# A change to a kernel

A Trainium2 kernel in Tile. Each change is traced through the code before it is run; then its result is given, and at the end why.

## The kernel

This version passes the check below.

~~~python
from contextlib import ExitStack
import concourse.bass as bass
import concourse.tile as tile
from concourse import mybir
from concourse._compat import with_exitstack
from concourse.masks import make_identity
F32 = mybir.dt.float32
F16 = mybir.dt.float16
BF16 = mybir.dt.bfloat16
I32 = mybir.dt.int32
U16 = mybir.dt.uint16
AF = mybir.ActivationFunctionType
ALU = mybir.AluOpType
AX = mybir.AxisListType
NEG_SLOPE = 0.2
EPS_DEN = 1e-16
EPS_LN = 1e-5
NO_EDGE = -1e30
def kernel_body(tc: tile.TileContext, *args):
    with ExitStack() as ctx:
        flags = ctx.enter_context(tc.tile_pool(name="flags", bufs=1))
        ctx.enter_context(tc.manual_schedule())
        flag = flags.tile([1, 1], I32, name="flag")
        again = gat_pass(tc, flag, *args)
        with tc.If(again != 0):
            gat_pass(tc, None, *args)
@with_exitstack
def gat_pass(
    ctx: ExitStack,
    tc: tile.TileContext,
    flag,
    x: bass.AP,
    src: bass.AP,
    dst: bass.AP,
    w1: bass.AP,
    a_src1: bass.AP,
    a_dst1: bass.AP,
    b1: bass.AP,
    w2: bass.AP,
    a_src2: bass.AP,
    a_dst2: bass.AP,
    b2: bass.AP,
    out: bass.AP,
):
    nc = tc.nc
    P = 128
    N, D = x.shape
    H = a_src1.shape[0]
    E = src.shape[0]
    NT = N // P
    DC = D // P
    HALF = D // 2
    EC = E // P
    EH = EC // 2
    HK = DC // 2
    HN = N // 2
    L, R = slice(0, HALF), slice(HALF, D)
    assert N == NT * P and NT == 4 and D == DC * P and E == EC * P and EC == 2 * EH and EH <= P
    assert N <= 512 and HALF <= 512 and DC == 2 * HK
    const = ctx.enter_context(tc.tile_pool(name="const", bufs=1))
    keep = ctx.enter_context(tc.tile_pool(name="keep", bufs=1))
    wpool = ctx.enter_context(tc.tile_pool(name="weights", bufs=1))
    hpool = ctx.enter_context(tc.tile_pool(name="hpool", bufs=2))
    small = ctx.enter_context(tc.tile_pool(name="small", bufs=4))
    qpool = ctx.enter_context(tc.tile_pool(name="qpool", bufs=4))
    counting = ExitStack()
    ohp = counting.enter_context(tc.tile_pool(name="onehot", bufs=1))
    mm = ctx.enter_context(tc.tile_pool(name="mm", bufs=5, space=bass.MemoryType.PSUM))
    tr = ctx.enter_context(tc.tile_pool(name="tr", bufs=2, space=bass.MemoryType.PSUM))
    bc = ctx.enter_context(tc.tile_pool(name="bc", bufs=1, space=bass.MemoryType.PSUM))
    def row_bcast(ap_row):
        return bass.AP(tensor=ap_row.tensor, offset=ap_row.offset, ap=[[0, P], [1, D]])
    idx_i = ohp.tile([EH, 2, 2, P], I32, name="idx_i")
    for j, v in enumerate((dst, src)):
        nc.sync.dma_start(idx_i[:, j], v.rearrange("(r c p) -> c r p", p=P, c=EH))
    def load_x():
        t_ = hpool.tile([P, NT, D], F32, name="hs")
        for t in range(NT):
            nc.sync.dma_start(t_[:, t, :], x[t * P:(t + 1) * P, :])
        return t_
    W1, W2, A = {}, {}, {}
    def load_w(W, h, slot, m):
        t1 = wpool.tile([P, HK, HALF], F32, name=f"{slot}t1")
        upper = m[:HK * P, :].rearrange("(k p) d -> p k d", p=P)
        nc.sync.dma_start(t1, upper[:, :, L])
        nc.gpsimd.dma_start(t1, upper[:, :, R], accum_op=ALU.add)
        W[h] = []
        for r in range(2):
            w = wpool.tile([P, HK, D], F32, name=f"{slot}{r}")
            for k in range(r * HK, (r + 1) * HK):
                nc.sync.dma_start(w[:, k - r * HK, :], m[k * P:(k + 1) * P, :])
            W[h].append(w)
        W[h].append(t1)
        def rest():
            nc.gpsimd.dma_start(W[h][0][:, :, R], m[HK * P:, R].rearrange("(k p) d -> p k d", p=P),
                                accum_op=ALU.add)
        return rest
    def load_w1(h, slot="w2"):
        return load_w(W1, h, slot, w1[:, h * D:(h + 1) * D])
    def load_w2(h, slot="w1"):
        return load_w(W2, h, slot, w2[h * D:(h + 1) * D, :])
    def load_a(h, a_s, a_d):
        A[h] = []
        for name, a in (("a_s", a_s), ("a_d", a_d)):
            v = wpool.tile([P, D], F32, name=name)
            nc.sync.dma_start(v, row_bcast(a))
            A[h].append(v)
    x_sb = hpool.tile([P, NT, D], F32, name="hs")
    W1[0] = [wpool.tile([P, HK, D], F32, name=f"w1{r}") for r in range(2)]
    nc.scalar.dma_start(x_sb[:, 2, :], x[2 * P:3 * P, :])
    for cols, tiles in ((L, (3,)), (R, (0, 1))):
        for r in range(2):
            nc.sync.dma_start(W1[0][r][:, :, cols],
                              w1[r * HK * P:(r + 1) * HK * P, cols].rearrange("(k p) d -> p k d", p=P))
        for t in tiles:
            nc.sync.dma_start(x_sb[:, t, :], x[t * P:(t + 1) * P, :])
    b1_rows = ohp.tile([H * DC, P], F32, name="b1_rows")
    nc.sync.dma_start(b1_rows, b1.rearrange("(j p) -> j p", p=P))
    load_a(0, a_src1[0], a_dst1[0])
    zeros = ohp.tile([P, 512], BF16, name="zeros")
    nc.vector.memset(zeros, 0.0)
    idle = bc.tile([P, 512], F32, name="bc")
    def keep_warm(n):
        for _ in range(n):
            nc.tensor.matmul(idle, zeros[:, :P], zeros, start=True, stop=True)
    keep_warm(9)
    nodes = ohp.tile([P, N], F16, name="nodes")
    nc.gpsimd.iota(nodes, pattern=[[1, N]], base=0, channel_multiplier=0,
                   allow_small_or_imprecise_dtypes=True)
    ident = const.tile([P, P], F32, name="ident")
    make_identity(nc, ident)
    eps_ln = const.tile([P, 1], F32, name="eps_ln")
    nc.vector.memset(eps_ln, EPS_LN)
    ones = const.tile([P, 1], F32, name="ones")
    nc.vector.memset(ones, 1.0)
    picks = const.tile([P, 2], F32, name="picks")
    for j in range(2):
        nc.vector.tensor_reduce(picks[:, j:j + 1], ident.rearrange("p (j k) -> p k j", k=32)[:, j, :], axis=AX.X,
                                op=ALU.add)
    far = const.tile([P, 1], F32, name="far")
    nc.vector.memset(far, -NO_EDGE)
    xT = keep.tile([P, DC, N], F32, name="xT")
    def turn_x(t):
        for ks in (range(4), range(4, DC)):
            ps = mm.tile([P, 512], F32, name="mm")
            for j, k in enumerate(ks):
                nc.tensor.transpose(ps[:, j * P:(j + 1) * P], x_sb[:, t, k * P:(k + 1) * P], ident)
            nc.scalar.copy(xT[:, ks.start:ks.stop, t * P:(t + 1) * P],
                           ps[:, :len(ks) * P].rearrange("p (k n) -> p k n", n=P))
    general = flag is None
    idx_f = ohp.tile([EH, 2, 2, P], F32, name="idx_f")
    if general:
        nc.vector.tensor_copy(idx_f, idx_i)
        idx = ohp.tile([P, 2, EC], F32, name="idx")
        psi = tr.tile([P, 512], F32, name="tr")
        for j in range(2):
            for r in range(2):
                nc.tensor.transpose(psi[:, (2 * j + r) * EH:(2 * j + r + 1) * EH], idx_f[:, j, r, :],
                                    ident[:EH, :EH])
        nc.vector.tensor_copy(idx, psi[:, :2 * EC].rearrange("p (j c) -> p j c", j=2))
    else:
        B, SLACK = 32, 10
        blocks = []
        for c in range(EC):
            m = (c + 0.5) * P * N / E
            b = int(m // B)
            lo, hi = b - (m - b * B < SLACK), b + ((b + 1) * B - m < SLACK)
            blocks.append(range(max(lo, 0), min(hi, N // B - 1) + 1))
        at = [0]
        for b in blocks:
            at.append(at[-1] + len(b))
        NB = at[EC]
        assert NB + EC <= 512 and max(map(len, blocks)) <= 2
        pick = ohp.tile([EH, NB], F32, name="pick")
        base = ohp.tile([P, NB], F32, name="base")
        lo = 0
        while lo < EC:
            hi, k = lo + 1, len(blocks[lo])
            while hi % EH and blocks[hi] == blocks[lo]:
                hi += 1
            copy = nc.vector.tensor_copy if lo < 5 * EC // 8 else nc.scalar.copy
            copy(pick[:, at[lo]:at[hi]].rearrange("p (c k) -> p c k", k=k),
                 ident[:EH, lo % EH:(hi - 1) % EH + 1].unsqueeze(2).to_broadcast([EH, hi - lo, k]))
            for j, b in enumerate(blocks[lo]):
                nc.gpsimd.memset(base[:, at[lo]:at[hi]].rearrange("p (c k) -> p c k", k=k)[:, :, j], float(b * B))
            lo = hi
        nc.vector.tensor_copy(idx_f, idx_i)
        turn_x(2)
        psi = tr.tile([P, 512], F32, name="tr")
        for r in range(2):
            cols = slice(at[r * EH], at[(r + 1) * EH])
            nc.tensor.matmul(psi[:, cols], idx_f[:, 0, r, :], pick[:, cols], start=True, stop=True)
        for r in range(2):
            nc.tensor.transpose(psi[:, NB + r * EH:NB + (r + 1) * EH], idx_f[:, 1, r, :], ident[:EH, :EH])
        rel = ohp.tile([P, NB], F16, name="rel")
        nc.vector.tensor_tensor(rel, psi[:, :NB], base, op=ALU.subtract)
        idx = ohp.tile([P, EC], F32, name="idx")
        nc.vector.tensor_copy(idx, psi[:, NB:NB + EC])
    cnt = keep.tile([P, NT, N], F32, name="cnt")
    absent = keep.tile([P, NT, N], BF16, name="absent")
    xS = keep.tile([P, 3, HK, HN], F32, name="xS")
    scr = keep.tile([P, D], BF16, name="scr")
    V = keep.tile([P, DC, 2], F32, name="V")
    al2 = keep.tile([P, 2, NT], F32, name="al2")
    own2 = keep.tile([P, NT], F32, name="own2")
    def left(aT, s):
        a11, a12 = aT[:, :HK, :HN], aT[:, HK:, :HN]
        a21, a22 = aT[:, :HK, HN:], aT[:, HK:, HN:]
        tt = nc.vector.tensor_tensor
        return dict(P1=a11, P2=a12, P3=s[:, 2], P4=a22, P5=s[:, 0], P6=s[:, 1], P7=a21), [
            lambda: tt(s[:, 0], a21, a22, op=ALU.subtract),
            lambda: tt(s[:, 1], s[:, 0], a11, op=ALU.subtract),
            lambda: tt(a21, a11, a21, op=ALU.subtract),
            lambda: tt(s[:, 2], a12, s[:, 1], op=ALU.add),
        ]
    def right(W_, slot):
        lo, hi, t1 = W_
        b11, t3, b21, b22 = lo[:, :, L], lo[:, :, R], hi[:, :, L], hi[:, :, R]
        t2, t4 = (wpool.tile([P, HK, HALF], F32, name=f"{slot}t{j}") for j in (2, 4))
        tt = nc.vector.tensor_tensor
        return dict(P1=b11, P2=b21, P3=b22, P4=t4, P5=t1, P6=t2, P7=t3), [
            lambda: tt(t2, t1, b22, op=ALU.add),
            lambda: tt(t4, t2, b21, op=ALU.add),
        ]
    def product(ps, A_, B_, p, i, start, between=None):
        for k in range(HK):
            if between and k == HK - 1:
                between()
            nc.tensor.matmul(ps[:, :HALF], A_[p][:, k, i * P:(i + 1) * P], B_[p][:, k, :],
                             start=start and k == 0, stop=k == HK - 1, skip_group_check=True)
    HS, AL, BC = {}, {}, {}
    def new_alpha(h):
        AL[h] = (small.tile([P, NT], F32, name="al_s"), small.tile([P, NT], F32, name="al_d"))
    def half_logits(h, t):
        return [lambda al=al, a=a, sign=sign: nc.vector.scalar_tensor_tensor(
            scr, HS[h][:, t, :], sign, a, op0=ALU.mult, op1=ALU.mult, accum_out=al[:, t:t + 1])
            for al, a, sign in zip(AL[h], A[h], (1.0, -1.0))]
    def logits(h, feats, t):
        for al, a, sign in zip(AL[h], A[h], (1.0, -1.0)):
            nc.vector.scalar_tensor_tensor(scr, feats[:, t, :], sign, a, op0=ALU.mult,
                                           op1=ALU.mult, accum_out=al[:, t:t + 1])
    def projection(h, XA, B_):
        HS[h] = hs = hpool.tile([P, NT, D], F32, name="hs")
        new_alpha(h)
        bank = {}
        tt = nc.vector.tensor_tensor
        def pair(p, i, start, empty):
            def multiply():
                if start:
                    bank[i] = mm.tile([P, 512], F32, name="mm")
                product(bank[i], XA, B_, p, i, start)
            return multiply, lambda: empty(i, bank[i][:, :HALF])
        steps = [
            ("P1", True, lambda i, ps: nc.scalar.copy(hs[:, 2 + i, L], ps)),
            ("P2", False, lambda i, ps: nc.scalar.copy(hs[:, i, L], ps)),
            ("P6", True, lambda i, ps: tt(hs[:, i, R], hs[:, 2 + i, L], ps, op=ALU.add)),
            ("P7", True, lambda i, ps: tt(hs[:, 2 + i, R], hs[:, i, R], ps, op=ALU.add)),
            ("P4", False, lambda i, ps: tt(hs[:, 2 + i, L], hs[:, i, R], ps, op=ALU.add)),
            ("P5", True, lambda i, ps: tt(hs[:, 2 + i, R], ps, hs[:, 2 + i, R], op=ALU.subtract)),
            ("P3", False, lambda i, ps: tt(hs[:, i, R], ps, hs[:, i, R], op=ALU.subtract)),
        ]
        return [pair(p, i, start, empty) for p, start, empty in steps for i in range(2)]
    def second(h, A_, B_):
        bank = {}
        def pair(p, i, start, acc, new):
            def multiply(between=None):
                if start:
                    bank[i] = mm.tile([P, 512], F32, name="mm")
                product(bank[i], A_, B_, p, i, start, between)
            def empty():
                a, ps = acc(i), bank[i][:, :HALF]
                if new and (h == 0 or h == H - 1 and p == "P1"):
                    nc.vector.tensor_scalar(a, ps, -1.0 if p == "P7" else 1.0, None, op0=ALU.mult)
                else:
                    nc.vector.tensor_tensor(a, a, ps, op=ALU.subtract if p == "P7" else ALU.add)
            return multiply, empty
        steps = [
            ("P1", True, lambda i: u2[:, i, :], True),
            ("P2", False, lambda i: h2[:, i, L], True),
            ("P6", True, lambda i: u2[:, i, :], False),
            ("P7", True, lambda i: h2[:, 2 + i, R], True),
            ("P4", False, lambda i: h2[:, 2 + i, L], True),
            ("P5", True, lambda i: h2[:, 2 + i, R], False),
            ("P3", False, lambda i: h2[:, i, R], True),
        ]
        return [pair(p, i, *rest) for p, *rest in steps for i in range(2)]
    load_w1(1, "w2")()
    sums1 = {name: wpool.tile([P, HK, HALF], F32, name=f"w2t{j}") for name, j in (("P6", 2), ("P4", 4))}
    for n, (r, cols) in enumerate(((0, L), (0, R), (1, R), (1, L))):
        part = w1[r * HK * P:(r + 1) * HK * P, D:2 * D][:, cols].rearrange("(k p) d -> p k d", p=P)
        for name in ("P6", "P4") if n < 3 else ("P4",):
            if n:
                nc.gpsimd.dma_start(sums1[name], part, accum_op=ALU.add)
            else:
                nc.sync.dma_start(sums1[name], part)
    b1T = const.tile([P, H * DC], F32, name="b1T")
    nb1T = const.tile([P, H * DC], F32, name="nb1T")
    def counted(t, ps):
        nc.scalar.copy(cnt[:, t, :], ps[:, :N])
        nc.scalar.activation(absent[:, t, :], ps[:, :N], AF.Relu, bias=far, scale=NO_EDGE)
    def whole_projection(h):
        HS[h] = hs = hpool.tile([P, NT, D], F32, name="hs")
        new_alpha(h)
        bank = {}
        def step(t, cols, r):
            def multiply():
                if r == 0:
                    bank[t, cols.start] = mm.tile([P, 512], F32, name="mm")
                ps = bank[t, cols.start][:, :HALF]
                for k in range(HK):
                    nc.tensor.matmul(ps, xT[:, r * HK + k, t * P:(t + 1) * P], W1[h][r][:, k, cols],
                                     start=r == 0 and k == 0, stop=r == 1 and k == HK - 1)
                if r == 1:
                    nc.scalar.copy(hs[:, t, cols], ps)
            return multiply
        groups = ((2, L), (3, L), (2, R), (3, R), (0, L), (0, R), (1, L), (1, R))
        return [step(t, cols, r) for t, cols in groups for r in range(2)]
    def spread(h):
        pool, name = (bc, "bc") if h else (tr, "tr")
        BC[h] = pool.tile([P, 512], F32, name=name)
        for t in range(NT):
            nc.tensor.transpose(BC[h][:, t * P:(t + 1) * P],
                                AL[h][0][:, t:t + 1].to_broadcast([P, P]), ident)
    def lift(h, t):
        q = qpool.tile([P, N], F32, name="q")
        nc.scalar.activation(q, BC[h][:, :N], AF.Identity, bias=AL[h][1][:, t:t + 1], scale=-1.0)
        return q
    def leak(q):
        nc.vector.scalar_tensor_tensor(q, q, NEG_SLOPE, q, op0=ALU.mult, op1=ALU.min)
    def rank(q, t):
        nmax = small.tile([P, 1], F32, name="nmax")
        nc.vector.tensor_tensor_reduce(out=q, in0=q, in1=absent[:, t, :], scale=1.0, scalar=-NO_EDGE,
                                       op0=ALU.add, op1=ALU.min, accum_out=nmax)
        nc.scalar.activation(q, q, AF.Exp, bias=nmax, scale=-1.0)
        return q
    def turn_b1():
        psb = mm.tile([P, 512], F32, name="mm")
        nc.tensor.transpose(psb[:, :H * DC], b1_rows, ident[:H * DC, :H * DC])
        nc.scalar.copy(b1T, psb[:, :H * DC])
        nc.scalar.activation(nb1T, psb[:, :H * DC], AF.Copy, scale=-1.0)
    XA, xsums = left(xT, xS)
    lo_, hi_, t1_ = W1[1]
    B1 = dict(P1=lo_[:, :, L], P2=hi_[:, :, L], P3=hi_[:, :, R], P5=t1_, P7=lo_[:, :, R], **sums1)
    items = whole_projection(0)
    again = None
    if not general:
        order = []
        for g in range(NT):
            rs = [[c for c in range(EC) if int((c + 0.5) * P * N / E) // B == b] for b in range(g * 4, g * 4 + 4)]
            while any(rs):
                order.append([r.pop(0) for r in rs if r])
        hits = {}
        for b in (b for bs in blocks for b in bs):
            hits[b] = hits.get(b, 0) + 1
        todo = dict(hits)
        cps, done = {}, 0
        od = ohp.tile([P, NB, B], BF16, name="odw", bufs=1)
        def destinations(lo, hi):
            lo, hi = at[lo], at[hi]
            nc.vector.tensor_tensor(od[:, lo:hi, :],
                                    rel[:, lo:hi].unsqueeze(2).to_broadcast([P, hi - lo, B]),
                                    nodes[:, :B].unsqueeze(1).to_broadcast([P, hi - lo, B]),
                                    op=ALU.is_equal)
        def inside():
            below = ohp.tile([P, NB], F16, name="below")
            nc.vector.tensor_scalar(below, rel, float(B), None, op0=ALU.is_lt)
            nc.vector.scalar_tensor_tensor(below, rel, 0.0, below, op0=ALU.is_ge, op1=ALU.mult, accum_out=found)
        def sources(wave):
            hot = {}
            for c in wave:
                hot[c] = ohp.tile([P, N], BF16, name="os", bufs=32)
                nc.vector.tensor_scalar(hot[c], nodes, idx[:, c:c + 1], None, op0=ALU.is_equal)
            return hot
        queues = [[] for _ in range(0, P, B)]
        def count(batch, hot, rest):
            nonlocal done
            for c, b in ((c, b) for wave in batch for c in wave for b in blocks[c]):
                queues[b * B % P // B].append((c, b, hot[c]))
            while any(queues) and (rest or all(queues) or sum(map(len, queues)) > 3):
                for c, b, h_ in [q_.pop(0) for q_ in queues if q_]:
                    t, r = b * B // P, b * B % P
                    if t not in cps:
                        pool, name = (bc, "bc") if t == 2 else (tr, "tr")
                        cps[t] = pool.tile([P, 512], F32, name=name)
                    nc.tensor.matmul(cps[t][r:r + B, :N], od[:, at[c] + b - blocks[c][0], :], h_,
                                     start=todo[b] == hits[b], stop=todo[b] == 1,
                                     tile_position=(0, r), skip_group_check=True)
                    todo[b] -= 1
            while done < NT and all(todo[b] == 0 for b in range(done * P // B, (done + 1) * P // B)):
                counted(done, cps[done])
                done += 1
        turns = {1: 3, 5: 0, 9: 1}
        keep_warm(1)
        found = const.tile([P, 1], F32, name="found")
        pst = bc.tile([P, 512], F32, name="bc")
        wholes = len(items)
        extra = {0: [inside], 2: xsums[:1], 4: [lambda: logits(0, HS[0], 2)],
                 5: [xsums[1], lambda: logits(0, HS[0], 3)], 6: [*xsums[2:], lambda: logits(0, HS[0], 0)],
                 7: [lambda: logits(0, HS[0], 1)]}
        BW = 4
        batches = [order[i:i + BW] for i in range(0, len(order), BW)]
        pos, ready, quarter = 0, 0, EC // NT
        for n, batch in enumerate(batches):
            while ready <= max(c for wave in batch for c in wave):
                destinations(ready, ready + quarter)
                ready += quarter
            if n == 3:
                nc.vector.tensor_scalar(flag, pst[:1, :1], -1.0, float(E), op0=ALU.mult, op1=ALU.add)
            hot = {c: o for wave in batch for c, o in sources(wave).items()}
            for f in extra.pop(n, []):
                f()
            want = min(((n + 1) * (wholes + 4) * BW + len(order) - 1) // len(order), wholes + 4)
            while pos < want:
                if pos == wholes:
                    pairs = projection(1, XA, B1)
                    items += [lambda p=p: (p[0](), p[1]()) for p in pairs[:4]]
                if pos in turns:
                    turn_x(turns[pos])
                items[pos]()
                pos += 1
            if n == 2:
                turn_b1()
            if n + 1 == len(batches):
                spread(0)
                q = [lift(0, t) for t in range(NT)]
                for t in range(NT - 1):
                    leak(q[t])
                for t in range(NT - 1):
                    rank(q[t], t)
            if n == 1:
                nc.tensor.matmul(pst[:1, :1], found, ones, start=True, stop=True)
            if n == 4:
                again = nc.values_load(flag[:1, :1], min_val=0, max_val=E)
            count(batch, hot, n + 1 == len(batches))
        assert not extra and pos == len(items) and done == NT
    else:
        for t in range(NT):
            ps = mm.tile([P, 512], F32, name="mm")
            for c in range(EC):
                o1 = ohp.tile([P, P], BF16, name="od", bufs=4)
                o2 = ohp.tile([P, N], BF16, name="os", bufs=32)
                nc.vector.tensor_scalar(o1, nodes[:, t * P:(t + 1) * P], idx[:, 0, c:c + 1], None,
                                        op0=ALU.is_equal)
                nc.vector.tensor_scalar(o2, nodes, idx[:, 1, c:c + 1], None, op0=ALU.is_equal)
                nc.tensor.matmul(ps[:, :N], o1, o2, start=c == 0, stop=c == EC - 1)
            counted(t, ps)
            turn_x(t)
        turn_b1()
        for f in items + xsums:
            f()
        for t in range(NT):
            logits(0, HS[0], t)
        pairs = projection(1, XA, B1)
        for m, e in pairs[:4]:
            m()
            e()
        spread(0)
        q = [lift(0, t) for t in range(NT)]
        for t in range(NT - 1):
            leak(q[t])
        for t in range(NT - 1):
            rank(q[t], t)
    counting.close()
    late = ctx.enter_context(tc.tile_pool(name="late", bufs=1))
    h2 = late.tile([P, NT, D], F32, name="h2")
    u2 = late.tile([P, 2, HALF], F32, name="u2")
    gT = late.tile([P, DC, N], F32, name="gT")
    gS = late.tile([P, 3, HK, HN], F32, name="gS")
    PT = late.tile([P, NT, N], F32, name="PT")
    pS = late.tile([P, 3, 2, HN], F32, name="pS")
    work = ctx.enter_context(tc.tile_pool(name="work", bufs=2))
    def weigh(q, t, scale=True):
        den = small.tile([P, 1], F32, name="den")
        nc.vector.scalar_tensor_tensor(q, q, 1.0, cnt[:, t, :], op0=ALU.mult, op1=ALU.mult,
                                       accum_out=den)
        rden = small.tile([P, 1], F32, name="rden")
        nc.vector.tensor_scalar(rden, den, EPS_DEN, None, op0=ALU.add)
        nc.vector.reciprocal(rden, rden)
        if scale:
            nc.vector.tensor_scalar(q, q, rden, None, op0=ALU.mult)
        return rden
    def turn(q, t):
        ps = tr.tile([P, 512], F32, name="tr")
        for s in range(NT):
            nc.tensor.transpose(ps[:, s * P:(s + 1) * P], q[:, s * P:(s + 1) * P], ident)
        nc.scalar.copy(PT[:, :, t * P:(t + 1) * P], ps[:, :N].rearrange("p (s d) -> p s d", d=P))
    parted = {}
    def turn_out(q, t):
        apart = work.tile([P, N], F32, name="nr").bitcast(U16)
        nc.scalar.copy(apart.rearrange("p (h n) -> p h n", h=2), q.bitcast(U16).rearrange("p (n h) -> p h n", h=2))
        parted[t] = work.tile([P, N], F32, name="zr", bufs=3).bitcast(U16)
        nc.sync.dma_start(parted[t].rearrange("p (j d) -> p j d", d=P), apart, transpose=True)
    def turn_in(t):
        nc.scalar.copy(PT.rearrange("p s n -> p (s n)").bitcast(U16).rearrange("p (s n h) -> p s n h", s=NT, h=2)[
            :, :, t * P:(t + 1) * P, :], parted.pop(t).rearrange("p (h s d) -> p s d h", h=2, s=NT))
    def elu(h, c, z, cols, name, spare=None):
        j = h * DC + c
        n = z.shape[-1]
        neg = work.tile([P, n], F32, name=f"n{name}")
        pos = work.tile([P, n], F32, name=f"z{name}", bufs=3 if name == "r" else 2) if spare is None else spare
        nc.scalar.activation(neg, z, AF.Relu, bias=nb1T[:, j:j + 1], scale=-1.0)
        nc.scalar.activation(pos, z, AF.Relu, bias=b1T[:, j:j + 1])
        nc.scalar.activation(neg, neg, AF.Exp, scale=-1.0)
        return lambda: nc.vector.scalar_tensor_tensor(gT[:, c, cols], neg, -1.0, pos, op0=ALU.add, op1=ALU.add)
    def aggregate(h, c):
        ps = mm.tile([P, 512], F32, name="mm")
        for s in range(NT):
            nc.tensor.matmul(ps[:, :N], HS[h][:, s, c * P:(c + 1) * P], PT[:, s, :],
                             start=(s == 0), stop=(s == NT - 1))
        return elu(h, c, ps[:, :N], slice(0, N), "r")
    near, far_ = slice(0, HN), slice(HN, N)
    def left_sums(h):
        hs = HS[h]
        a11, a12, a21, a22 = hs[:, :2, L], hs[:, 2:, L], hs[:, :2, R], hs[:, 2:, R]
        s1, s2, s4 = (gS.rearrange("p a k n -> p a (k n)")[:, j, :].rearrange("p (k n) -> p k n", k=2)
                      for j in range(3))
        tt = nc.vector.tensor_tensor
        return dict(P1=a11, P2=a12, P3=s4, P4=a22, P5=s1, P6=s2, P7=a21), [
            lambda: tt(s1, a21, a22, op=ALU.subtract),
            lambda: tt(s2, s1, a11, op=ALU.subtract),
            lambda: tt(a21, a11, a21, op=ALU.subtract),
            lambda: tt(s4, a12, s2, op=ALU.add),
        ]
    def right_sums():
        b11, b12, b21, b22 = PT[:, :2, near], PT[:, :2, far_], PT[:, 2:, near], PT[:, 2:, far_]
        t1, t2, t4 = pS[:, 0], pS[:, 1], pS[:, 2]
        tt = nc.vector.tensor_tensor
        return dict(P1=b11, P2=b21, P3=b22, P4=t4, P5=t1, P6=t2, P7=b12), [
            lambda: tt(t1, b11, b12, op=ALU.add),
            lambda: tt(t2, t1, b22, op=ALU.add),
            lambda: tt(b12, b12, b22, op=ALU.add),
            lambda: tt(t4, t2, b21, op=ALU.add),
        ]
    def mixed(h, A_, B_, fill):
        tt = nc.vector.tensor_tensor
        behind = []
        def some(n):
            for f in fill[:n]:
                f()
            del fill[:n]
        for c in range(HK):
            u = work.tile([P, HN], F32, name="u")
            w = work.tile([P, HN], F32, name="w")
            zr = work.tile([P, N], F32, name="zr", bufs=3)
            bank = {}
            def part(p, over=None):
                if over is None:
                    bank[p] = mm.tile([P, 512], F32, name="mm")
                else:
                    bank[p] = bank[over]
                for k in range(2):
                    nc.tensor.matmul(bank[p][:, :HN], A_[p][:, k, c * P:(c + 1) * P], B_[p][:, k, :],
                                     start=over is None and k == 0, stop=k == 1, skip_group_check=True)
                return bank[p][:, :HN]
            nc.scalar.copy(u, part("P1"))
            if behind:
                behind = behind[0]()
            tt(u, u, part("P6"), op=ALU.add)
            tt(w, u, part("P7"), op=ALU.add)
            for f in behind[:1]:
                f()
            near_l = elu(h, c, part("P2", over="P1"), near, "l")
            some(1)
            tt(zr[:, far_], part("P5"), w, op=ALU.subtract)
            for f in behind[1:]:
                f()
            tt(zr[:, near], u, part("P4", over="P7"), op=ALU.add)
            near_l()
            tt(u, part("P3", over="P5"), u, op=ALU.subtract)
            some(-(-len(fill) // (2 * (HK - c) - 1)))
            def others(c=c, u=u, zr=zr):
                return [elu(h, HK + c, zr, slice(0, N), "r", spare=zr), elu(h, c, u, far_, "l", spare=u)]
            behind = [others]
        return behind[0]()
    load_a(1, a_src1[1], a_dst1[1])
    AA, lsums = left_sums(0)
    BB, rsums = right_sums()
    some_logits = half_logits(1, 2)
    def give(t):
        weigh(q[t], t)
        turn_out(q[t], t)
    done = {n: (lambda n=n: pairs[n][1]()) for n in range(4, 13)}
    beside = {4: [lambda: give(0)], 5: [done[4]], 6: [done[5]], 7: [done[6], lambda: give(1)],
              8: [done[7], lambda: leak(q[3]), lambda: rank(q[3], 3), lambda: turn_in(0)], 9: [lambda: give(2), done[8]],
              10: [lambda: give(3), lambda: turn_in(1), done[9]], 11: [done[10], lsums[0]],
              12: [done[11], lambda: turn_in(2), *lsums[1:3]], 13: [done[12], lambda: turn_in(3), *rsums[:2]]}
    for n in range(4, 14):
        pairs[n][0]()
        for f in beside[n]:
            f()
        if n == 10:
            load_w2(0)()
            B2, pending = right(W2[0], "w1")
    pairs[13][1]()
    for f in rsums[2:]:
        f()
    besides = [lsums[3], *some_logits]
    for h in range(H - 1):
        if h + 2 < H:
            load_w1(h + 2)()
        else:
            A[H] = []
            for j, a in ((2, a_src2[0]), (4, a_dst2[0])):
                v = wpool.tile([P, HK, HALF], F32, name=f"w2t{j}").rearrange("p k n -> p (k n)")[:, :D]
                nc.sync.dma_start(v, row_bcast(a))
                A[H].append(v)
            last_sum = load_w2(H - 1, "w2")
        GA, gsums = left(gT, gS)
        if h + 2 < H:
            finish = mixed(h, AA, BB, besides + [p for t in ((0, 1) if h else (0, 1, 3)) for p in half_logits(h + 1, t)])
        else:
            finish = []
            for c in range(DC):
                finish.append(aggregate(h, c))
                if c:
                    finish.pop(0)()
                if c < 2:
                    logits(h + 1, HS[h + 1], c)
                else:
                    for k in ((0, 1), (2,), (3,), (4, 5))[c - 2]:
                        for v, a, sign in zip(range(2), A[H], (1.0, -1.0)):
                            nc.vector.scalar_tensor_tensor(scr, W2[H - 1][k // HK][:, k % HK, :], sign, a,
                                                           op0=ALU.mult, op1=ALU.mult, accum_out=V[:, k, v:v + 1])
        besides = []
        if h + 2 < H:
            load_a(h + 2, a_src1[h + 2], a_dst1[h + 2])
        pairs = second(h, GA, B2)
        for m, _ in pairs[:2]:
            m()
        pairs[0][1]()
        for f in finish:
            f()
        gsums[0]()
        pairs[1][1]()
        gsums[1]()
        if pending:
            pending.pop(0)()
        spread(h + 1)
        pairs[2][0]()
        gsums[2]()
        pairs[3][0]()
        gsums[3]()
        if pending:
            pending.pop(0)()
        pairs[2][1]()
        pairs[3][1]()
        last = h + 2 == H
        q = [lift(h + 1, 0)]
        for n in range(2, 7):
            (m0, e0), (m1, e1) = pairs[2 * n:2 * n + 2]
            m0()
            if not last:
                m1()
            if n < 6:
                leak(q[n - 2])
                rank(q[n - 2], n - 2)
            if n < 5:
                q.append(lift(h + 1, n - 1))
            if last:
                if n > 3:
                    turn(q[n - 4], n - 4)
                if n == 6:
                    weigh(q[3], 3)
                m1(lambda: turn(q[3], 3) if n == 6 else None)
            if not last and n == 6:
                turn_in(0)
                weigh(q[2], 2)
                turn_out(q[2], 2)
            e0()
            if last and 2 < n < 6:
                weigh(q[n - 3], n - 3)
            if not last and 3 < n < 6:
                weigh(q[n - 4], n - 4)
                turn_out(q[n - 4], n - 4)
            if not last and n == 6:
                weigh(q[3], 3)
                turn_out(q[3], 3)
                load_w2(h + 1)()
            e1()
        if h + 2 < H:
            B_, sums = right(W1[h + 2], "w2")
            pairs = projection(h + 2, XA, B_)
            for n in range(14):
                pairs[n][0]()
                if n == 0:
                    turn_in(1)
                    B2, sums2 = right(W2[h + 1], "w1")
                if n in (1, 3):
                    sums[n // 2]()
                if n == 1:
                    AA, sums3 = left_sums(h + 1) if h + 3 < H else (None, [])
                pairs[n][1]()
                if n in (2, 4):
                    turn_in(1 + n // 2)
                if n == 5 and h + 3 < H:
                    BB, sums3 = right_sums()
                if 1 <= n < 9 and h + 3 < H:
                    sums3.pop(0)()
                if n in (9, 10):
                    sums2.pop(0)()
                if n in (11, 13):
                    logits(h + 2, HS[h + 2], 2 + (n - 11) // 2)
        else:
            last_sum()
            B2, sums2 = right(W2[H - 1], "w1")
    xr = load_x()
    b2_bc = wpool.tile([P, HK, D], F32, name="w10")[:, 0, :]
    nc.sync.dma_start(b2_bc, row_bcast(b2))
    AL[H] = (al2[:, 0, :], al2[:, 1, :])
    GA, gsums = left(gT, gS)
    finish = []
    parts = [(h2[:, 2 + i, L], i, ALU.add) for i in range(2)] + [
        (h2[:, j + i, R], i, ALU.subtract) for j in (2, 0) for i in range(2)]
    def fold(parts):
        for part, i, op in parts:
            nc.vector.tensor_tensor(part, part, u2[:, i, :], op=op)
    for c in range(DC):
        finish.append(aggregate(H - 1, c))
        if c:
            finish.pop(0)()
        if c == 0:
            fold(parts)
        elif c < 5:
            logits(H, h2, c - 1)
        if c in (2, 4):
            sums2.pop(0)()
    rows = tr.tile([P, 512], F32, name="tr")
    nc.vector.memset(rows, 0.0)
    def add_rows(lhsT, rhs, j, cols, start, stop):
        nc.tensor.matmul(rows[32 * j:32 * j + 2, cols], lhsT, rhs, start=start, stop=stop,
                         tile_position=(0, 32 * j), skip_group_check=True)
    every = slice(0, N)
    pairs = second(H - 1, GA, B2)
    pairs[0][0]()
    for c in range(4):
        add_rows(V[:, c, :], gT[:, c, :], c, every, True, c == 3)
    pairs[1][0]()
    pairs[0][1]()
    finish.pop(0)()
    for c in (4, 5):
        add_rows(V[:, c, :], gT[:, c, :], c - 4, every, False, True)
    for t in range(NT):
        add_rows(al2[:, :, t], ident, 2, slice(t * P, (t + 1) * P), False, t == NT - 1)
    row2 = work.tile([P, N], F32, name="nr")
    nc.scalar.copy(row2, rows[:, :N])
    gsums[0]()
    gsums[1]()
    pairs[1][1]()
    pairs[2][0]()
    BC[H] = bc.tile([P, 512], F32, name="bc")
    nc.tensor.matmul(BC[H][:, :N], picks[:, 0:1].to_broadcast([P, P]), row2, start=True, stop=True)
    own = tr.tile([P, 512], F32, name="tr")
    for t in range(NT):
        nc.tensor.matmul(own[:, t:t + 1], row2[:, t * P:(t + 1) * P], picks[:, 1:2], start=True, stop=True)
    gsums[2]()
    pairs[3][0]()
    gsums[3]()
    nc.vector.tensor_copy(own2, own[:, :NT])
    AL[H] = (None, own2)
    pairs[2][1]()
    pairs[3][1]()
    q, rden = [lift(H, 0)], []
    for n in range(2, 7):
        (m0, e0), (m1, e1) = pairs[2 * n:2 * n + 2]
        m0()
        m1()
        if n < 6:
            leak(q[n - 2])
            rank(q[n - 2], n - 2)
        if n < 5:
            q.append(lift(H, n - 1))
        if n < 6:
            e0()
        if n > 2:
            rden.append(weigh(q[n - 3], n - 3, scale=False))
            if n > 4:
                turn_in(n - 5)
            turn_out(q[n - 3], n - 3)
        if n == 6:
            fold(parts[2:4])
            e0()
        e1()
        if n == 2:
            fold(parts[:2])
    fold(parts[4:])
    def bias(t):
        nc.vector.tensor_tensor(xr[:, t, :], xr[:, t, :], b2_bc, op=ALU.add)
    bias(0)
    y = hpool.tile([P, NT, D], F32, name="hs")
    for t in range(NT):
        edges = (0, HALF, D) if t + 1 < NT else (0, HALF, HALF + 2 * P, D)
        parts = [slice(a, b) for a, b in zip(edges, edges[1:])]
        st = small.tile([P, len(parts), nc.vector.BN_STATS_DIM], F32, name=f"st{len(parts)}")
        for g, cols in enumerate(parts):
            ps = mm.tile([P, 512], F32, name="mm")
            for s in (2, 3, 0, 1):
                nc.tensor.matmul(ps[:, :cols.stop - cols.start], PT[:, s, t * P:(t + 1) * P], h2[:, s, cols],
                                 start=(s == 2), stop=(s == 1))
            if t < 2 and g == 0:
                turn_in(2 + t)
            nc.vector.scalar_tensor_tensor(y[:, t, cols], ps[:, :cols.stop - cols.start], rden[t], xr[:, t, cols],
                                           op0=ALU.mult, op1=ALU.add)
            nc.vector.bn_stats(st[:, g, :], y[:, t, cols])
            if g == 0 and t + 1 < NT:
                bias(t + 1)
        mv = small.tile([P, nc.vector.BN_AGGR_DIM], F32, name="mv")
        nc.vector.bn_aggr(mv, st)
        rstd = small.tile([P, 1], F32, name="rstd")
        nc.scalar.activation(rstd, mv[:, 1:2], AF.Sqrt, bias=eps_ln)
        nc.vector.reciprocal(rstd, rstd)
        halves = ((slice(0, D), nc.sync),) if t + 1 < NT else ((L, nc.sync), (R, nc.scalar))
        for cols, queue in halves:
            nc.vector.tensor_scalar(y[:, t, cols], y[:, t, cols], mv[:, 0:1], rstd, op0=ALU.subtract, op1=ALU.mult)
            queue.dma_start(out[t * P:(t + 1) * P, cols], y[:, t, cols])
    return again
_INS = ['x', 'src', 'dst', 'L0_gnn_W1', 'L0_gnn_a_src1', 'L0_gnn_a_dst1', 'L0_gnn_b1',
        'L0_gnn_W2', 'L0_gnn_a_src2', 'L0_gnn_a_dst2', 'L0_gnn_b2']
_OUTS = [((512, 768), 'float32')]
def kernel(**inputs):
    import numpy as _np
    import concourse.bacc as _bacc
    import concourse.tile as _tile
    from concourse import mybir as _mybir
    from concourse.bass_utils import run_bass_kernel_spmd as _run
    nc = _bacc.Bacc("TRN2", target_bir_lowering=False, num_devices=1)
    arrays, args = {}, []
    for name in _INS:
        a = _np.ascontiguousarray(inputs[name])
        arrays[f"in_{name}_dram"] = a
        args.append(nc.dram_tensor(f"in_{name}_dram", a.shape, _mybir.dt.from_np(a.dtype), kind="ExternalInput").ap())
    for i, (shape, dtype) in enumerate(_OUTS):
        dt = _mybir.dt.from_np(_np.dtype(dtype))
        args.append(nc.dram_tensor(f"out_{i}_dram", shape, dt, kind="ExternalOutput").ap())
    with _tile.TileContext(nc) as tc:
        kernel_body(tc, *args)
    r = _run(nc, [arrays], core_ids=[0])
    got = tuple(r.results[0][f"out_{i}_dram"] for i in range(len(_OUTS)))
    return got[0]
~~~

## The check

Each version is built for the chip and then run in the instruction-level simulator with its race detector on. The run must end, and the outputs must be finite and agree with the reference within bounds. A version can fail by a data race, a semaphore race, a deadlock, NaN or inf, wrong values, a read of memory that it has not written, or a refusal by the build. The simulator fills memory that was never written with NaN and refuses most reads of bytes that still belong to an earlier tile. Tile gives a tile its slot at its first write; tiles of one tag take their slots in the order in which the code first writes them, while other ready work may be reordered; a deadlock over slots is found when the kernel is built. The race detector takes semaphore waits and drains, with what follows from them, as order. Queue order serves between TensorE's matmuls and transposes, except in the row-tile case below; on another engine it does not order a compute instruction's write after an earlier compute instruction's read, whatever the distance. It also counts as data races, when nothing orders them, two engines on one PSUM bank and 32-partition quadrant, reads included; two matmuls from different row tiles of one tiling mode into one bank and quadrant; and two Pool instructions in which different Q7 cores both read or both write the same 16 partitions, the cores being counted from each operand's start partition. A wait on an engine's compute instruction covers its earlier compute instructions. Most reads of SBUF or PSUM bytes last written under another tensor's name are refused, padding included.

## Change 1, to the kernel above

~~~diff
--- before.py
+++ after.py
@@ -65,9 +65,10 @@
     qpool = ctx.enter_context(tc.tile_pool(name="qpool", bufs=4))
     counting = ExitStack()
     ohp = counting.enter_context(tc.tile_pool(name="onehot", bufs=1))
-    mm = ctx.enter_context(tc.tile_pool(name="mm", bufs=5, space=bass.MemoryType.PSUM))
     tr = ctx.enter_context(tc.tile_pool(name="tr", bufs=2, space=bass.MemoryType.PSUM))
     bc = ctx.enter_context(tc.tile_pool(name="bc", bufs=1, space=bass.MemoryType.PSUM))
+    mm = counting.enter_context(tc.tile_pool(name="mm0", bufs=3, space=bass.MemoryType.PSUM))
+    held = counting.enter_context(tc.tile_pool(name="held", bufs=2, space=bass.MemoryType.PSUM))
     def row_bcast(ap_row):
         return bass.AP(tensor=ap_row.tensor, offset=ap_row.offset, ap=[[0, P], [1, D]])
     idx_i = ohp.tile([EH, 2, 2, P], I32, name="idx_i")
@@ -107,15 +108,31 @@
             A[h].append(v)
     x_sb = hpool.tile([P, NT, D], F32, name="hs")
     W1[0] = [wpool.tile([P, HK, D], F32, name=f"w1{r}") for r in range(2)]
-    nc.scalar.dma_start(x_sb[:, 2, :], x[2 * P:3 * P, :])
-    for cols, tiles in ((L, (3,)), (R, (0, 1))):
-        for r in range(2):
-            nc.sync.dma_start(W1[0][r][:, :, cols],
-                              w1[r * HK * P:(r + 1) * HK * P, cols].rearrange("(k p) d -> p k d", p=P))
-        for t in tiles:
-            nc.sync.dma_start(x_sb[:, t, :], x[t * P:(t + 1) * P, :])
+    def block(m, r, cols):
+        return m[r * HK * P:(r + 1) * HK * P, cols].rearrange("(k p) d -> p k d", p=P)
+    w1_0 = w1[:, :D]
+    for r, cols in enumerate((L, R)):
+        nc.scalar.dma_start(x_sb[:, :2, cols], x[:2 * P, cols].rearrange("(t p) d -> p t d", p=P))
+        nc.sync.dma_start(W1[0][r][:, :, L], block(w1_0, r, L))
+    for t in (2, 3):
+        nc.sync.dma_start(x_sb[:, t, :], x[t * P:(t + 1) * P, :])
     b1_rows = ohp.tile([H * DC, P], F32, name="b1_rows")
     nc.sync.dma_start(b1_rows, b1.rearrange("(j p) -> j p", p=P))
+    W1[0].append(wpool.tile([P, HK, HALF], F32, name="w1t1"))
+    nc.sync.dma_start(W1[0][2], block(w1_0, 0, L))
+    for r in (1, 0):
+        nc.sync.dma_start(W1[0][r][:, :, R], block(w1_0, r, R))
+    def sums_by_dma(W_, m, slot):
+        lo_, hi_, t1_ = W_
+        t2, t4 = (wpool.tile([P, HK, HALF], F32, name=f"{slot}t{j}") for j in (2, 4))
+        for t_, cols in ((t2, R), (t4, L)):
+            nc.sync.dma_start(t_, block(m, 1, cols))
+        def additions():
+            nc.gpsimd.dma_start(t2, t1_, accum_op=ALU.add)
+            nc.gpsimd.dma_start(t4, t2, accum_op=ALU.add)
+        return dict(P1=lo_[:, :, L], P2=hi_[:, :, L], P3=hi_[:, :, R], P4=t4, P5=t1_, P6=t2,
+                    P7=lo_[:, :, R]), additions
+    B0, additions0 = sums_by_dma(W1[0], w1_0, "w1")
     load_a(0, a_src1[0], a_dst1[0])
     zeros = ohp.tile([P, 512], BF16, name="zeros")
     nc.vector.memset(zeros, 0.0)
@@ -140,13 +157,12 @@
     far = const.tile([P, 1], F32, name="far")
     nc.vector.memset(far, -NO_EDGE)
     xT = keep.tile([P, DC, N], F32, name="xT")
-    def turn_x(t):
-        for ks in (range(4), range(4, DC)):
-            ps = mm.tile([P, 512], F32, name="mm")
-            for j, k in enumerate(ks):
-                nc.tensor.transpose(ps[:, j * P:(j + 1) * P], x_sb[:, t, k * P:(k + 1) * P], ident)
-            nc.scalar.copy(xT[:, ks.start:ks.stop, t * P:(t + 1) * P],
-                           ps[:, :len(ks) * P].rearrange("p (k n) -> p k n", n=P))
+    def turn_x(t, r):
+        ps = mm.tile([P, 512], F32, name="mm")
+        for k in range(HK):
+            nc.tensor.transpose(ps[:, k * P:(k + 1) * P], x_sb[:, t, (r * HK + k) * P:(r * HK + k + 1) * P], ident)
+        nc.scalar.copy(xT[:, r * HK:(r + 1) * HK, t * P:(t + 1) * P],
+                       ps[:, :HALF].rearrange("p (k n) -> p k n", n=P))
     general = flag is None
     idx_f = ohp.tile([EH, 2, 2, P], F32, name="idx_f")
     if general:
@@ -185,7 +201,8 @@
                 nc.gpsimd.memset(base[:, at[lo]:at[hi]].rearrange("p (c k) -> p c k", k=k)[:, :, j], float(b * B))
             lo = hi
         nc.vector.tensor_copy(idx_f, idx_i)
-        turn_x(2)
+        turn_x(0, 0)
+        turn_x(1, 0)
         psi = tr.tile([P, 512], F32, name="tr")
         for r in range(2):
             cols = slice(at[r * EH], at[(r + 1) * EH])
@@ -284,37 +301,45 @@
             ("P3", False, lambda i: h2[:, i, R], True),
         ]
         return [pair(p, i, *rest) for p, *rest in steps for i in range(2)]
+    nc.gpsimd.dma_start(W1[0][2], block(w1_0, 0, R), accum_op=ALU.add)
+    nc.gpsimd.dma_start(W1[0][0][:, :, R], block(w1_0, 1, R), accum_op=ALU.add)
+    additions0()
     load_w1(1, "w2")()
-    sums1 = {name: wpool.tile([P, HK, HALF], F32, name=f"w2t{j}") for name, j in (("P6", 2), ("P4", 4))}
-    for n, (r, cols) in enumerate(((0, L), (0, R), (1, R), (1, L))):
-        part = w1[r * HK * P:(r + 1) * HK * P, D:2 * D][:, cols].rearrange("(k p) d -> p k d", p=P)
-        for name in ("P6", "P4") if n < 3 else ("P4",):
-            if n:
-                nc.gpsimd.dma_start(sums1[name], part, accum_op=ALU.add)
-            else:
-                nc.sync.dma_start(sums1[name], part)
+    B1, additions1 = sums_by_dma(W1[1], w1[:, D:2 * D], "w2")
+    additions1()
     b1T = const.tile([P, H * DC], F32, name="b1T")
     nb1T = const.tile([P, H * DC], F32, name="nb1T")
     def counted(t, ps):
         nc.scalar.copy(cnt[:, t, :], ps[:, :N])
         nc.scalar.activation(absent[:, t, :], ps[:, :N], AF.Relu, bias=far, scale=NO_EDGE)
-    def whole_projection(h):
+    def first_projection(h, XA, B_):
         HS[h] = hs = hpool.tile([P, NT, D], F32, name="hs")
         new_alpha(h)
         bank = {}
-        def step(t, cols, r):
+        def step(p, over, i, out, op):
             def multiply():
-                if r == 0:
-                    bank[t, cols.start] = mm.tile([P, 512], F32, name="mm")
-                ps = bank[t, cols.start][:, :HALF]
-                for k in range(HK):
-                    nc.tensor.matmul(ps, xT[:, r * HK + k, t * P:(t + 1) * P], W1[h][r][:, k, cols],
-                                     start=r == 0 and k == 0, stop=r == 1 and k == HK - 1)
-                if r == 1:
-                    nc.scalar.copy(hs[:, t, cols], ps)
-            return multiply
-        groups = ((2, L), (3, L), (2, R), (3, R), (0, L), (0, R), (1, L), (1, R))
-        return [step(t, cols, r) for t, cols in groups for r in range(2)]
+                if over is None:
+                    bank[p, i] = (held if p == "P1" else mm).tile([P, 512], F32, name="held" if p == "P1" else "mm")
+                else:
+                    bank[p, i] = bank[over, i]
+                product(bank[p, i], XA, B_, p, i, over is None)
+            def empty():
+                ps, o = bank[p, i][:, :HALF], out(i)
+                if op is None:
+                    nc.scalar.copy(o, ps)
+                else:
+                    nc.vector.tensor_tensor(o, o, ps, op=op)
+            return multiply, empty, op is not None
+        steps = [
+            ("P1", None, lambda i: hs[:, i, L], None),
+            ("P2", None, lambda i: hs[:, i, L], ALU.add),
+            ("P5", None, lambda i: hs[:, 2 + i, R], None),
+            ("P3", "P5", lambda i: hs[:, i, R], None),
+            ("P6", "P1", lambda i: hs[:, i, R], ALU.subtract),
+            ("P7", "P1", lambda i: hs[:, 2 + i, R], ALU.subtract),
+            ("P4", "P1", lambda i: hs[:, 2 + i, L], None),
+        ]
+        return [step(p, over, i, out, op) for p, over, out, op in steps for i in range(2)]
     def spread(h):
         pool, name = (bc, "bc") if h else (tr, "tr")
         BC[h] = pool.tile([P, 512], F32, name=name)
@@ -339,9 +364,7 @@
         nc.scalar.copy(b1T, psb[:, :H * DC])
         nc.scalar.activation(nb1T, psb[:, :H * DC], AF.Copy, scale=-1.0)
     XA, xsums = left(xT, xS)
-    lo_, hi_, t1_ = W1[1]
-    B1 = dict(P1=lo_[:, :, L], P2=hi_[:, :, L], P3=hi_[:, :, R], P5=t1_, P7=lo_[:, :, R], **sums1)
-    items = whole_projection(0)
+    items = first_projection(0, XA, B0)
     again = None
     if not general:
         order = []
@@ -365,9 +388,21 @@
             below = ohp.tile([P, NB], F16, name="below")
             nc.vector.tensor_scalar(below, rel, float(B), None, op0=ALU.is_lt)
             nc.vector.scalar_tensor_tensor(below, rel, 0.0, below, op0=ALU.is_ge, op1=ALU.mult, accum_out=found)
-        def sources(wave):
+        nidx = ohp.tile([P, EC], F32, name="nidx")
+        nc.scalar.activation(nidx, idx, AF.Copy, scale=-1.0)
+        def sources(chunks, with_scalar, between):
             hot = {}
-            for c in wave:
+            shared = chunks[3::4] if with_scalar else []
+            own = [c for c in chunks if c not in shared]
+            for c in shared:
+                hot[c] = ohp.tile([P, N], BF16, name="os", bufs=32)
+                off = ohp.tile([P, N], F16, name="off", bufs=2)
+                nc.scalar.activation(off, nodes, AF.Abs, bias=nidx[:, c:c + 1])
+                nc.scalar.activation(hot[c], off, AF.Relu, bias=ones, scale=-1.0)
+            for j, c in enumerate(own):
+                if j == len(own) // 2:
+                    for f in between:
+                        f()
                 hot[c] = ohp.tile([P, N], BF16, name="os", bufs=32)
                 nc.vector.tensor_scalar(hot[c], nodes, idx[:, c:c + 1], None, op0=ALU.is_equal)
             return hot
@@ -389,34 +424,41 @@
             while done < NT and all(todo[b] == 0 for b in range(done * P // B, (done + 1) * P // B)):
                 counted(done, cps[done])
                 done += 1
-        turns = {1: 3, 5: 0, 9: 1}
+        turns = {1: [(0, 1), (1, 1)], 3: [(2, 0), (3, 0), (2, 1), (3, 1)]}
         keep_warm(1)
         found = const.tile([P, 1], F32, name="found")
         pst = bc.tile([P, 512], F32, name="bc")
         wholes = len(items)
-        extra = {0: [inside], 2: xsums[:1], 4: [lambda: logits(0, HS[0], 2)],
-                 5: [xsums[1], lambda: logits(0, HS[0], 3)], 6: [*xsums[2:], lambda: logits(0, HS[0], 0)],
-                 7: [lambda: logits(0, HS[0], 1)]}
+        s1, s2, s3, s4 = xsums
+        extra = {0: [inside], 1: [s1, s2, s4], 3: [s3], 5: [lambda: logits(0, HS[0], 0)],
+                 6: [lambda: logits(0, HS[0], 1), lambda: logits(0, HS[0], 2)], 7: [lambda: logits(0, HS[0], 3)]}
+        wants = [3, 4, 7, 10, 12, 14, 16, 18]
         BW = 4
         batches = [order[i:i + BW] for i in range(0, len(order), BW)]
-        pos, ready, quarter = 0, 0, EC // NT
+        pos, ready, quarter, waiting = 0, 0, EC // NT, []
         for n, batch in enumerate(batches):
-            while ready <= max(c for wave in batch for c in wave):
+            chunks = [c for wave in batch for c in wave]
+            while ready <= max(chunks):
                 destinations(ready, ready + quarter)
                 ready += quarter
             if n == 3:
                 nc.vector.tensor_scalar(flag, pst[:1, :1], -1.0, float(E), op0=ALU.mult, op1=ALU.add)
-            hot = {c: o for wave in batch for c, o in sources(wave).items()}
+            hot = sources(chunks, n > 1, waiting)
+            waiting = []
             for f in extra.pop(n, []):
                 f()
-            want = min(((n + 1) * (wholes + 4) * BW + len(order) - 1) // len(order), wholes + 4)
-            while pos < want:
+            while n < len(wants) and pos < wants[n]:
                 if pos == wholes:
                     pairs = projection(1, XA, B1)
-                    items += [lambda p=p: (p[0](), p[1]()) for p in pairs[:4]]
-                if pos in turns:
-                    turn_x(turns[pos])
-                items[pos]()
+                    items += [(m, e, False) for m, e in pairs[:4]]
+                for t, r in turns.get(pos, []):
+                    turn_x(t, r)
+                multiply, empty, on_vector = items[pos]
+                multiply()
+                if on_vector:
+                    waiting.append(empty)
+                else:
+                    empty()
                 pos += 1
             if n == 2:
                 turn_b1()
@@ -432,7 +474,7 @@
             if n == 4:
                 again = nc.values_load(flag[:1, :1], min_val=0, max_val=E)
             count(batch, hot, n + 1 == len(batches))
-        assert not extra and pos == len(items) and done == NT
+        assert not extra and not waiting and pos == len(items) and done == NT
     else:
         for t in range(NT):
             ps = mm.tile([P, 512], F32, name="mm")
@@ -444,10 +486,14 @@
                 nc.vector.tensor_scalar(o2, nodes, idx[:, 1, c:c + 1], None, op0=ALU.is_equal)
                 nc.tensor.matmul(ps[:, :N], o1, o2, start=c == 0, stop=c == EC - 1)
             counted(t, ps)
-            turn_x(t)
+            for r in range(2):
+                turn_x(t, r)
         turn_b1()
-        for f in items + xsums:
+        for f in xsums:
             f()
+        for m, e, _ in items:
+            m()
+            e()
         for t in range(NT):
             logits(0, HS[0], t)
         pairs = projection(1, XA, B1)
@@ -461,6 +507,7 @@
         for t in range(NT - 1):
             rank(q[t], t)
     counting.close()
+    mm = ctx.enter_context(tc.tile_pool(name="mm", bufs=5, space=bass.MemoryType.PSUM))
     late = ctx.enter_context(tc.tile_pool(name="late", bufs=1))
     h2 = late.tile([P, NT, D], F32, name="h2")
     u2 = late.tile([P, 2, HALF], F32, name="u2")
~~~

### Trace

1. The diff in order.
- Pools: `mm` (5 banks) becomes `mm0` (3) plus `held` (2), both in `counting`. `tr` and `bc` are unchanged.
- Loads: x tiles 0 and 1 come first. `w1t1`, `w1t2` and `w1t4` are used for head 0, and `sums_by_dma` accumulates on the Pool queue.
- `turn_x(t, r)` turns one half, three transposes into one bank. The opening call becomes `(0,0)` and `(1,0)`.
- `B1` now comes from `sums_by_dma`.
- `whole_projection` becomes `first_projection`, a seven-product scheme with P1 in `held`.
- `sources` gains a ScalarE path, using `nidx` and `off`, and runs delayed `between` work.
- `turns`, `extra` and `wants` are new tables; the batch loop keeps `waiting`.
- The general branch runs `xsums` before the items.
- `mm` is bound again with 5 banks after `counting.close()`.

2. PSUM count. 3 + 2 + 2 + 1 = 8 banks while counting, and 5 + 2 + 1 = 8 afterwards. The Trainium skill gives 8 banks of 2 KiB per partition. After the close, the closures look up the rebound `mm`. Pairs 0 to 3 of head 1 (P1 and P2) have used up their old banks by then, and pair 4 is P6 with `start` True, so it takes a new bank. This closes.

3. SBUF. The wpool names `w1t1`, `w1t2`, `w1t4`, `w2t2` and `w2t4` existed already with shape [P,3,384]. Growth is in `ohp` only: `nidx` and two `off` slots of 1024 bytes. The late and work pools that follow `ohp` are larger than it (about 69 KB), so the peak is not raised.

4. How many batches? The passing code has `extra` keys up to 7 and asserts `not extra`, and `NB + EC <= 512` rules out EC = 256. That points to an EC below 256 and, with `BW = 4`, at least 8 batches, n = 0..7 among them. `wants` has 8 entries ending in 18 = 14 + 4, which agrees with `pos == len(items)`.

5. Algebra of `first_projection`. Is c22 right? P5 is copied to `hs[:, 2+i, R]`; then P1+P6+P7 is subtracted. P1+P6+P7 = P5 − a21·b12 − a22·b22, so c22 follows. c12 = (P5+P3) − (P1+P6) and c21 = P1+P6+P7+P4 also match `projection`. P6, P7 and P4 pass `start` False onto the `held` bank, whose columns P1 has already written, so they add.

6. Delayed empties: can P7 add into `held` before P6 is read? P6 (items 8, 9) is multiplied in n = 3 (`wants[3]` = 10). Its empties run inside `sources` at n = 4, before items 10 and 11 in that trip. P7's run at n = 5, before items 12 and 13. P2's second empty runs at n = 2. The order holds.

7. Head 0 weights: `t1` is b11, then gains b12 on the Pool queue; `w10[:, :, R]` gains b22; `t2` is b22 plus `t1`; `t4` is b21 plus `t2`. These are traced after both of their sources, and Tile makes the waits.

8. Who writes `xT`, and when? `turn_x(t, r)` writes `xT[:, r*HK:(r+1)*HK, t*P:(t+1)*P]`. Before the loop: t = 0 and 1, r = 0, so columns 0 to 255 of the first three k. `turns = {1: [(0, 1), (1, 1)], 3: [(2, 0), (3, 0), (2, 1), (3, 1)]}` issues the rest when `pos` reaches 1 and 3.
- Trip n = 0: `extra[0]` is `inside`. Then `pos < wants[0]` = 3 runs items 0, 1 and 2. Position 1 turns (0,1) and (1,1). The trip stops with pos = 3, and the turns at position 3 have not been issued.
- Trip n = 1: `sources(...)`, then `for f in extra.pop(n, []): f()`, where `extra[1]` is `[s1, s2, s4]`. Only then does the `while` loop start with pos = 3 and call `turn_x(2, 0)`, `turn_x(3, 0)`, `turn_x(2, 1)`, `turn_x(3, 1)`.

9. What does `s1` read? `xsums[0]` is `tt(s[:, 0], a21, a22, op=ALU.subtract)` with `a21 = aT[:, :HK, HN:]` and `a22 = aT[:, HK:, HN:]`, where HN = 256. That is columns 256 to 511 of `xT`, the columns of x tiles 2 and 3. Is there an earlier writer? `xT` is a single tile of the bufs=1 `keep` pool, written only by `turn_x` and by `s3`. At `s1` only t = 0 and 1 are written. No writer of columns 256 to 511 precedes it.

10. Could scheduling save it? Dependencies follow the traced order, so the later `turn_x` writes become writes after the read, and Tile makes them wait for `s1`. The read then certainly meets unwritten bytes. In the previous code tile 2 was turned before the loop and tile 3 at position 1, both before `xsums[:1]` at n = 2, so that order was sound.

11. What follows: `s2` takes `s[:, 0]`, `s4` takes `s[:, 1]`, and P5, P3 and P6 multiply them. The never-written bytes are NaN in the simulator, so feature blocks would turn NaN as well; the first event is the read itself.

12. Remaining places. `sources` with ScalarE: relu(1 − |node − idx|) is an exact one-hot for integers, and `ones` and `nidx` are written before. `os` has 32 slots for at most 16 chunks per batch. `x_sb` is last read in n = 1, before HS[1] takes its slot at n = 6. These close.

13. Forecast: the weight sums, the banks and the algebra hold, but `s1` in trip n = 1 is issued ahead of the four `turn_x` calls that fill its operand. It is certain on every schedule and is met early. The expected failure is a read of memory never written; NaN is the alternative label for the same fault.

Verdict before the run: it reads memory that it has not written, or goes out of bounds (chance of passing: 4 in 100).

### Result

The version read memory that it had not written, or went out of bounds.

~~~text
RuntimeError: Attempt to read data for sbuf tensor xT_148 (id: 24) accessed memory that's uninitialized
~~~

## Trying a fix

Steps 8 and 9 found this fault: the uninitialized tensor `xT_148` is the `xT` whose columns 256 to 511 `s1` reads in trip 1, before `turn_x` fills them at position 3. A repair must place `s1`, `s2` and `s4` between those turns and item 4.

~~~diff
--- before.py
+++ after.py
@@ -431,5 +431,5 @@
         wholes = len(items)
         s1, s2, s3, s4 = xsums
-        extra = {0: [inside], 1: [s1, s2, s4], 3: [s3], 5: [lambda: logits(0, HS[0], 0)],
+        extra = {0: [inside], 2: [s1, s2, s4], 3: [s3], 5: [lambda: logits(0, HS[0], 0)],
                  6: [lambda: logits(0, HS[0], 1), lambda: logits(0, HS[0], 2)], 7: [lambda: logits(0, HS[0], 3)]}
         wants = [3, 4, 7, 10, 12, 14, 16, 18]
~~~

Trip 1 turns tiles 2 and 3 at position 3, so all of `xT` is written when trip 2 runs the three sums. Items 4 to 6, the first readers of `xS`, follow in that trip; `s3` still comes after `s1` and before P7. No tile or bank is added. The remaining risk is a second fault hidden behind the early stop, in the weight sums, the delayed empties or the rebound PSUM pool. Chance of passing: 91 in 100.

The patched version passed the check.

The pass confirms that the sums now meet written columns; the general branch is not shown to have run, and the patched version was not run on a chip. The patch cures the fault and gives up forming three sums in trip 1. The cause's "must place" asks too much: only `s1` is due before item 4, `s2` and `s4` before item 6. Nor are the items "the first readers of `xS`": `s2` and `s4` read it earlier.

## Why change 1 failed

That bytes never written must as a rule not be read comes from the check; and Tile orders a read only after writes traced before it. Before the change, tile 2 was turned before the loop and tile 3 at position 1, which trip 0 reaches, while `s1` was issued in trip 2. A chip would be harmed: by the code, `s1`, `s2` and `s4` would be built from leftover bytes and not recomputed in that pass (not run).

The trace in hindsight. The trace's forecast was right. Steps 8 and 9 decided it: step 8 placed the position-3 turns in trip 1, after `extra[1]`, and step 9 found no earlier writer of those columns. Step 4 inferred at least eight batches from the constants, as the input shapes are not printed; the fault itself needs only `wants[0]` = 3, the key 3 in `turns` and `extra[1]`. The passing result bears out, in the simulator, the bank count, the product algebra, the delayed empties and the accumulated weight sums of steps 2, 5, 6 and 7, as far as the run exercised them, since the patched version changes only the trip in which three sums are issued.

To carry over. When work is hung on loop positions in one table and on trips in another, run the loop across the trip boundary and check whether a position equal to a trip's limit is served before or after the next trip's extras. Do this for each operand those extras read.
